# A change to a kernel

A Trainium2 kernel in Tile for eight cores. Each change is traced through the code before it is run; then its result is given, and at the end why.

## The inputs

From the reference program:

~~~python
kernel_name = 'mk_flamingo_gated_d1_seqx_r4_fa72eb'
~~~

The reference program's inputs, by name, type and shape, before any split over the cores:

~~~text
x: bfloat16 [8, 512, 256]
ctx_768: bfloat16 [8, 512, 192]
g_xattn: bfloat16 [1]
g_ffn: bfloat16 [1]
L0_xattn_Wq: bfloat16 [256, 256]
L0_xattn_bq: bfloat16 [256]
L0_xattn_Wk: bfloat16 [192, 256]
L0_xattn_bk: bfloat16 [256]
L0_xattn_Wv: bfloat16 [192, 256]
L0_xattn_bv: bfloat16 [256]
L0_xattn_Wo: bfloat16 [256, 256]
L0_xattn_bo: bfloat16 [256]
L0_ffn_gate_weight: bfloat16 [8, 256]
L0_ffn_w1: bfloat16 [8, 1024, 256]
L0_ffn_b1: bfloat16 [8, 1024]
L0_ffn_w2: bfloat16 [8, 256, 1024]
L0_ffn_b2: bfloat16 [8, 256]
~~~

## The kernel

This version passes the check below.

~~~python
import numpy as np
from contextlib import ExitStack
import concourse.bass as bass
import concourse.tile as tile
from concourse import mybir
from concourse.masks import make_identity
BF = mybir.dt.bfloat16
F32 = mybir.dt.float32
ALU = mybir.AluOpType
ACT = mybir.ActivationFunctionType
CORES = ("core_a", "core_b", "hbm")
GROUPS = [list(range(8))]
NE = 8
KTH = 4 * 256 * 6
ROUNDS = 13
NPRE = 3
def input_shard_spec():
    return {
        "x": (CORES, None, None),
        "ctx_768": (CORES, None, None),
        "L0_ffn_w1": (CORES, None, None),
        "L0_ffn_w2": (CORES, None, None),
    }
LIMIT = (60.0 * 4.0) ** 2
CLAMP = 10000.0
def kernel(tc, ins, outs):
    nc = tc.nc
    V, S, P, T, SY = nc.vector, nc.scalar, nc.gpsimd, nc.tensor, nc.sync
    out = outs[0]
    X = mybir.AxisListType.X
    with tc.sbuf_pool(name="const", bufs=1) as cp, tc.sbuf_pool(name="work", bufs=3) as wp, \
            tc.psum_pool(name="tp", bufs=2) as tp:
        def t1(shape, dt, name):
            return cp.tile(shape, dt, name=name)
        early = ExitStack()
        ap = early.enter_context(tc.sbuf_pool(name="early", bufs=1))
        def t0(shape, dt, name):
            return ap.tile(shape, dt, name=name)
        def ps_tile(shape, dt=F32):
            return tp.tile(shape, dt, name="tps")
        x_sb = t1([128, 4, 256], BF, "x_sb")
        xr = ins["x"][0].rearrange("(t p) c -> p t c", p=128)
        ctx_sb = t0([128, 4, 192], BF, "ctx_sb")
        wk_sb = t0([96, 2, 256], BF, "wk_sb")
        wq_sb = t0([128, 2, 256], BF, "wq_sb")
        wv_sb = t0([96, 2, 256], BF, "wv_sb")
        bias_sb = t1([1, 4, 256], BF, "bias_sb")
        SY.dma_start(out=x_sb[:, 0:2, :], in_=xr[:, 0:2, :])
        S.dma_start(out=ctx_sb[:], in_=ins["ctx_768"][0].rearrange("(t p) c -> p t c", p=128))
        SY.dma_start(out=wk_sb[:], in_=ins["L0_xattn_Wk"].rearrange("(t p) c -> p t c", p=96))
        S.dma_start(out=wq_sb[:], in_=ins["L0_xattn_Wq"].rearrange("(t p) c -> p t c", p=128))
        S.preload_act_table_set("exp_and_others")
        for j, n in enumerate(("q", "k")):
            SY.dma_start(out=bias_sb[:, j, :], in_=ins["L0_xattn_b" + n][None, :])
        SY.dma_start(out=wv_sb[:], in_=ins["L0_xattn_Wv"].rearrange("(t p) c -> p t c", p=96))
        bv_sb = t0([128, 256], BF, "bv_sb")
        SY.dma_start(out=bv_sb[:], in_=ins["L0_xattn_bv"][None, :].to_broadcast([128, 256]))
        SY.dma_start(out=x_sb[:, 2:4, :], in_=xr[:, 2:4, :])
        w1_sb = t0([128, 8, 256], BF, "w1_sb")
        SY.dma_start(out=w1_sb[:], in_=ins["L0_ffn_w1"][0].rearrange("(t p) c -> p t c", p=128))
        w2_sb = t0([128, 2, 1024], BF, "w2_sb")
        SY.dma_start(out=w2_sb[:], in_=ins["L0_ffn_w2"][0].rearrange("(t p) c -> p t c", p=128))
        wo_sb = t1([128, 2, 256], BF, "wo_sb")
        SY.dma_start(out=wo_sb[:], in_=ins["L0_xattn_Wo"].rearrange("(t p) c -> p t c", p=128))
        SY.dma_start(out=bias_sb[:, 3, :], in_=ins["L0_xattn_bo"][None, :])
        g_sb = t1([128, 2], BF, "g_sb")
        SY.dma_start(out=g_sb[:, 0:1], in_=ins["g_xattn"][None, :].to_broadcast([128, 1]))
        SY.dma_start(out=g_sb[:, 1:2], in_=ins["g_ffn"][None, :].to_broadcast([128, 1]))
        gw_sb = t1([8, 256], BF, "gw_sb")
        SY.dma_start(out=gw_sb[:], in_=ins["L0_ffn_gate_weight"][:, :])
        b1_sb = t1([64, 128], BF, "b1_sb")
        SY.dma_start(out=b1_sb[:], in_=ins["L0_ffn_b1"].rearrange("e (t p) -> (e t) p", p=128))
        b2_sb = t1([8, 256], BF, "b2_sb")
        SY.dma_start(out=b2_sb[:], in_=ins["L0_ffn_b2"][:, :])
        ones_bf = t1([128, 512], BF, "ones_bf")
        V.memset(ones_bf[:], 1.0)
        ident = t1([128, 128], BF, "ident")
        make_identity(nc, ident[:])
        def warm(n, rhs):
            ps = ps_tile([128, 512])
            for _ in range(n):
                T.matmul(out=ps[:, 0:rhs.shape[-1]], lhsT=ones_bf[0:rhs.shape[0], 0:128], rhs=rhs, start=True, stop=True)
        wq_p = t0([128, 2, 16, 32], BF, "wq_p")
        wk_p = t0([96, 2, 16, 32], BF, "wk_p")
        V.memset(wk_p[:].bitcast(F32), 0.0)
        V.memset(wq_p[:].bitcast(F32), 0.0)
        b_p = t0([1, 2, 16, 32], BF, "b_p")
        V.memset(b_p[:].bitcast(F32), 0.0)
        nhalf = t1([128, 4], F32, "nhalf")
        V.memset(nhalf[:], -0.5)
        v_aug = t1([128, 4, 16, 32], BF, "v_aug")
        P.memset(v_aug[:, :, :, 16:32], 1.0)
        def ln_stats(src, ts):
            n = len(ts)
            mv = wp.tile([128, 4, 2], F32, name="mv")
            sts = [wp.tile([128, 6], F32, name="st") for _ in ts]
            for st, t in zip(sts, ts):
                V.bn_stats(out=st[:], in_=src[:, t, :])
            for j, st in enumerate(sts):
                V.bn_aggr(out=mv[:, j, :], in_=st[:])
            ve = wp.tile([128, 4], F32, name="ve")
            V.tensor_scalar(out=ve[:, 0:n], in0=mv[:, 0:n, 1], scalar1=1e-5, scalar2=None, op0=ALU.add)
            rs = wp.tile([128, 4], F32, name="rs")
            P.tensor_tensor(out=rs[:, 0:n], in0=ve[:, 0:n], in1=nhalf[:, 0:n], op=ALU.pow)
            return mv, rs
        def ln_apply(src, dst, ts, mv, rs):
            for j, t in enumerate(ts):
                V.tensor_scalar(out=dst[:, t, :], in0=src[:, t, :], scalar1=mv[:, j, 0:1],
                                scalar2=rs[:, j:j + 1], op0=ALU.subtract, op1=ALU.mult)
        def transpose_tokens(src, dst, w, ts, *evacs):
            n = 128 * len(ts)
            ps = ps_tile([128, 2 * n], BF)
            for k in range(2):
                for j, t in enumerate(ts):
                    T.transpose(out=ps[0:w, k * n + 128 * j:k * n + 128 * j + 128], in_=src[:, t, w * k:w * k + w],
                                identity=ident[:])
            d = dst[0:w, :, 128 * ts[0]:128 * ts[0] + n]
            p_ = ps[0:w, :].rearrange("p (k n) -> p k n", k=2)
            if len(evacs) == 2:
                evacs[0](d[:, 0], p_[:, 0])
                evacs[1](d[:, 1], p_[:, 1])
            else:
                evacs[0](d, p_)
        def vcopy(o, i):
            V.tensor_copy(out=o, in_=i)
        def scopy(o, i):
            S.activation(out=o, in_=i, func=ACT.Identity)
        ctxT = t0([96, 2, 512], BF, "ctxT")
        xn = t0([128, 4, 256], BF, "xn")
        xnT = t0([128, 2, 512], BF, "xnT")
        bT = t1([128, 8], F32, "bT")
        qT = t1([128, 4, 512], BF, "qT")
        kT = t1([128, 4, 512], BF, "kT")
        def pad(wp_, w_):
            V.tensor_copy(out=wp_[:, :, :, 0:16], in_=w_[:].rearrange("p k (h d) -> p k h d", d=16))
        def bias_pad():
            V.tensor_copy(out=b_p[:, :, :, 0:16], in_=bias_sb[:, 0:2, :].rearrange("p k (h d) -> p k h d", d=16))
        def bias_columns():
            psb = ps_tile([128, 8])
            for j in range(8):
                T.matmul(out=psb[:, j:j + 1],
                         lhsT=b_p[0:1, j // 4, 4 * (j % 4):4 * (j % 4) + 4, :].rearrange("p h d -> p (h d)"),
                         rhs=ones_bf[0:1, 0:1], start=True, stop=True)
            V.tensor_copy(out=bT[:], in_=psb[:])
        def badd(eng, o, i, b):
            if eng is S:
                S.activation(out=o, in_=i, func=ACT.Identity, bias=b)
            else:
                V.tensor_scalar(out=o, in0=i, scalar1=b, scalar2=None, op0=ALU.add)
        def k_group(g, eng):
            ps = ps_tile([128, 512])
            for k in range(2):
                T.matmul(out=ps[:], lhsT=wk_p[:, k, 4 * g:4 * g + 4, :].rearrange("p h d -> p (h d)"),
                         rhs=ctxT[:, k, :], start=k == 0, stop=k == 1)
            badd(eng, kT[:, g, :], ps[:], bT[:, 4 + g:5 + g])
        def q_group(g, half, eng):
            ps = ps_tile([128, 256])
            for k in range(2):
                T.matmul(out=ps[:], lhsT=wq_p[:, k, 4 * g:4 * g + 4, :].rearrange("p h d -> p (h d)"),
                         rhs=xnT[:, k, 256 * half:256 * half + 256], start=k == 0, stop=k == 1)
            badd(eng, qT[:, g, 256 * half:256 * half + 256], ps[:], bT[:, g:g + 1])
        def v_pair(kp):
            ps = ps_tile([128, 2, 256])
            for u in range(2):
                kt = 2 * kp + u
                for k in range(2):
                    T.matmul(out=ps[:, u, :], lhsT=ctxT[:, k, 128 * kt:128 * kt + 128], rhs=wv_sb[:, k, :],
                             start=k == 0, stop=k == 1)
            for u in range(2):
                V.tensor_tensor(out=v_aug[:, 2 * kp + u, :, 0:16], in0=ps[:, u].rearrange("p (h d) -> p h d", d=16),
                                in1=bv_sb[:].rearrange("p (h d) -> p h d", d=16), op=ALU.add)
        tg = t1([128, 2], F32, "tg")
        onrm = t1([128, 4, 256], BF, "onrm")
        oT = t1([128, 2, 512], BF, "oT")
        def scores(scp, half, g, pair, kp):
            sc = scp.tile([128, 2, 512], F32, name="sc")
            for u in range(2):
                for j in range(2):
                    i = 2 * pair + j
                    kt = 2 * kp + u
                    T.matmul(out=sc[:, j, 256 * u:256 * u + 256],
                             lhsT=kT[32 * i:32 * i + 32, g, 128 * kt:128 * kt + 128],
                             rhs=qT[32 * i:32 * i + 32, g, 256 * half:256 * half + 256],
                             start=True, stop=True, tile_position=(32 * i, 0))
            pr = wp.tile([128, 2, 512], BF, name="pr")
            S.activation(out=pr[:], in_=sc[:], func=ACT.Exp, scale=0.25)
            return pr
        def weighted(pv, pr, half, g, pair, kp):
            for u in range(2):
                for j in range(2):
                    i = 2 * pair + j
                    kt = 2 * kp + u
                    T.matmul(out=pv[32 * i:32 * i + 32, :], lhsT=v_aug[:, kt, 4 * g + i, :],
                             rhs=pr[:, j, 256 * u:256 * u + 256], start=kt == 0, stop=kt == 3,
                             tile_position=(0, 32 * i))
        def unload(pv):
            o_un = wp.tile([128, 256], BF, name="o_un")
            V.tensor_copy(out=o_un[:], in_=pv[:])
            return o_un
        def normalise(o_un, half, g):
            ps = ps_tile([128, 2, 4, 32], BF)
            for t in range(2):
                T.transpose(out=ps[:, t].rearrange("p i d -> p (i d)"), in_=o_un[:, 128 * t:128 * t + 128],
                            identity=ident[:])
            rl = wp.tile([128, 2, 4, 1], F32, name="rl")
            V.reciprocal(out=rl[:], in_=ps[:, :, :, 16:17])
            for t in range(2):
                V.tensor_tensor(out=onrm[:, 2 * half + t, 64 * g:64 * g + 64].rearrange("p (i d) -> p i d", d=16),
                                in0=ps[:, t, :, 0:16], in1=rl[:, t].to_broadcast([128, 4, 16]), op=ALU.mult)
        wmy1 = t1([128, 2, 1024], BF, "wmy1")
        wmy2 = t1([128, 8, 256], BF, "wmy2")
        w1a = t1([128, NE, 2048], BF, "w1a")
        w2a = t1([128, NE, 2048], BF, "w2a")
        def w1_part(k, evac):
            ps = ps_tile([128, 1024], BF)
            for ht in range(8):
                T.transpose(out=ps[:, 128 * ht:128 * ht + 128], in_=w1_sb[:, ht, 128 * k:128 * k + 128],
                            identity=ident[:])
            evac(wmy1[:, k, :], ps[:])
        def w2_part(k, evac):
            ps = ps_tile([128, 1024], BF)
            for ht in range(8):
                T.transpose(out=ps[:, 128 * ht:128 * ht + 128], in_=w2_sb[:, k, 128 * ht:128 * ht + 128],
                            identity=ident[:])
            evac(wmy2[:, :, 128 * k:128 * k + 128], ps[:].rearrange("p (t d) -> p t d", t=8))
        def gather_weights():
            with tc.collective(replica_groups=GROUPS, shared_outs=[w1a[:], w2a[:]], sems=2) as cc:
                cc.remote_dma_broadcast_einops(w1a[:], wmy1[:].rearrange("p k h -> p (k h)"),
                                               remote_sem=cc.sems[0], repeat="R p f -> S p R f")
                cc.remote_dma_broadcast_einops(w2a[:], wmy2[:].rearrange("p k h -> p (k h)"),
                                               remote_sem=cc.sems[1], repeat="R p f -> S p R f")
                cc.wait_inc(cc.sems[0], 16, acquire=[w1a[:]])
                cc.wait_inc(cc.sems[1], 16, acquire=[w2a[:]])
        ident_f = t1([128, 128], F32, "ident_f")
        blk = t1([128, 4], BF, "blk")
        flag = t1([1, 1], mybir.dt.int32, "flag")
        P.memset(blk[:], 0.0)
        for i in range(4):
            P.memset(blk[32 * i:32 * i + 32, i:i + 1], 1.0)
        sq = [ap.tile([128, 4, 512], BF, name="sq%d" % a) for a in range(2)]
        nm = t1([128, 2, 16], F32, "nm")
        mq = t1([16, 2], F32, "mq")
        okh = t1([16, 1], BF, "okh")
        def squares(a, g):
            src = (kT, qT)[a]
            P.tensor_tensor(out=sq[a][:, g], in0=src[:, g], in1=src[:, g], op=ALU.mult)
        def norms(a):
            nrm = ps_tile([128, 4, 16])
            for g in range(4):
                for t in range(4):
                    T.matmul(out=nrm[:, t, 4 * g:4 * g + 4], lhsT=sq[a][:, g, 128 * t:128 * t + 128],
                             rhs=blk[:], start=True, stop=True)
            V.tensor_reduce(out=nm[:, a], in_=nrm[:].rearrange("p t h -> p h t"), axis=X, op=ALU.max)
        def norm_max():
            nmt = ps_tile([16, 2, 128])
            for a in range(2):
                T.transpose(out=nmt[:, a, :], in_=nm[:, a, :], identity=ident_f[:])
            V.tensor_reduce(out=mq[:], in_=nmt[:], axis=X, op=ALU.max)
            V.tensor_scalar(out=okh[:], in0=mq[:, 0:1], scalar1=mq[:, 1:2], scalar2=LIMIT, op0=ALU.mult,
                            op1=ALU.is_le)
        def set_flag():
            okc = ps_tile([1, 1])
            T.matmul(out=okc[:], lhsT=okh[:], rhs=ones_bf[0:16, 0:1], start=True, stop=True)
            V.tensor_scalar(out=flag[:], in0=okc[:], scalar1=15.5, scalar2=None, op0=ALU.is_lt)
        def safe_attention(sp):
            qf = qT[:].rearrange("p g q -> p (g q)")
            kf = kT[:].rearrange("p g q -> p (g q)")
            of = onrm[:].rearrange("p t c -> p (t c)")
            vf = v_aug[:].rearrange("p t h d -> p t (h d)")
            with tc.For_i(0, 4, 1) as g:
                k_t = sp.tile([128, 512], BF, name="k_t")
                V.tensor_copy(out=k_t[:], in_=kf[:, bass.ds(g * 512, 512)])
                v_t = sp.tile([128, 4, 128], BF, name="v_t")
                V.tensor_copy(out=v_t[:], in_=vf[:, :, bass.ds(g * 128, 128)])
                with tc.For_i(0, 4, 1) as qt:
                    q_t = sp.tile([128, 128], BF, name="q_t")
                    V.tensor_copy(out=q_t[:], in_=qf[:, bass.ds(g * 512 + qt * 128, 128)])
                    o_t = sp.tile([128, 64], BF, name="o_t")
                    for i in range(4):
                        ss = ps_tile([128, 512])
                        T.matmul(out=ss[:], lhsT=q_t[32 * i:32 * i + 16, :], rhs=k_t[32 * i:32 * i + 16, :],
                                 start=True, stop=True, tile_position=(32 * i, 0))
                        sv = sp.tile([128, 512], F32, name="sv")
                        V.tensor_scalar(out=sv[:], in0=ss[:], scalar1=0.25, scalar2=CLAMP, op0=ALU.mult, op1=ALU.min)
                        V.tensor_scalar(out=sv[:], in0=sv[:], scalar1=-CLAMP, scalar2=None, op0=ALU.max)
                        m = sp.tile([128, 1], F32, name="m")
                        V.tensor_reduce(out=m[:], in_=sv[:], axis=X, op=ALU.max)
                        V.tensor_scalar(out=m[:], in0=m[:], scalar1=-1.0, scalar2=None, op0=ALU.mult)
                        pe = sp.tile([128, 512], BF, name="pe")
                        l = sp.tile([128, 1], F32, name="l")
                        S.activation(out=pe[:], in_=sv[:], func=ACT.Exp, bias=m[:], accum_out=l[:])
                        V.reciprocal(out=l[:], in_=l[:])
                        pt = ps_tile([128, 512], BF)
                        for kt in range(4):
                            T.transpose(out=pt[:, 128 * kt:128 * kt + 128], in_=pe[:, 128 * kt:128 * kt + 128],
                                        identity=ident[:])
                        pts = sp.tile([128, 512], BF, name="pts")
                        V.tensor_copy(out=pts[:], in_=pt[:])
                        ov = ps_tile([128, 16])
                        for kt in range(4):
                            T.matmul(out=ov[:], lhsT=pts[:, 128 * kt:128 * kt + 128],
                                     rhs=v_t[:, kt, 32 * i:32 * i + 16], start=kt == 0, stop=kt == 3)
                        V.tensor_scalar(out=o_t[:, 16 * i:16 * i + 16], in0=ov[:], scalar1=l[:], scalar2=None,
                                        op0=ALU.mult)
                    V.tensor_copy(out=of[:, bass.ds(qt * 256 + g * 64, 64)], in_=o_t[:])
        x1 = t1([128, 4, 256], F32, "x1")
        x2n = t1([128, 4, 256], BF, "x2n")
        x2T = t1([128, 2, 512], BF, "x2T")
        lg = t1([128, 4, 8], F32, "lg")
        lgt = t1([128, 4, 8], F32, "lgt")
        gwT = t1([128, 2, 8], BF, "gwT")
        def finish_steps(half):
            ts = (2 * half, 2 * half + 1)
            transpose_tokens(onrm, oT, 128, ts, vcopy)
            yield
            for t in ts:
                ps = ps_tile([128, 256])
                T.matmul(out=ps[:], lhsT=ones_bf[0:1, 0:128], rhs=bias_sb[:, 3, :], start=True, stop=False)
                for k in range(2):
                    T.matmul(out=ps[:], lhsT=oT[:, k, 128 * t:128 * t + 128], rhs=wo_sb[:, k, :],
                             start=False, stop=k == 1)
                V.scalar_tensor_tensor(out=x1[:, t, :], in0=ps[:], scalar=tg[:, 0:1], in1=x_sb[:, t, :],
                                       op0=ALU.mult, op1=ALU.add)
            mr = ln_stats(x1, ts)
            yield
            ln_apply(x1, x2n, ts, *mr)
            yield
            transpose_tokens(x2n, x2T, 128, ts, vcopy)
            yield
            ps = ps_tile([128, 2, 8])
            for j, t in enumerate(ts):
                for k in range(2):
                    T.matmul(out=ps[:, j, :], lhsT=x2T[:, k, 128 * t:128 * t + 128], rhs=gwT[:, k, :],
                             start=k == 0, stop=k == 1)
            V.tensor_copy(out=lg[:, ts[0]:ts[0] + 2, :], in_=ps[:])
            V.tensor_scalar(out=lgt[:, ts[0]:ts[0] + 2, :], in0=ps[:], scalar1=tg[:, 1:2], scalar2=None, op0=ALU.mult)
        def finish_half(half):
            for _ in finish_steps(half):
                pass
        b1T = t1([128, 64], F32, "b1T")
        def small_transposes():
            ps = ps_tile([128, 64], BF)
            T.transpose(out=ps[:], in_=b1_sb[:], identity=ident[0:64, 0:64])
            V.tensor_copy(out=b1T[:], in_=ps[:])
            ps = ps_tile([128, 2, 8], BF)
            for k in range(2):
                T.transpose(out=ps[:, k, :], in_=gw_sb[:, 128 * k:128 * k + 128], identity=ident[0:8, 0:8])
            V.tensor_copy(out=gwT[:], in_=ps[:])
        hpre = [t1([128, 8, 256], BF, "hpre%d" % e) for e in range(NPRE)]
        def pre_step(e, hp_):
            ps = ps_tile([128, 2, 256])
            for u in range(2):
                ht = 2 * hp_ + u
                for k in range(2):
                    T.matmul(out=ps[:, u, :], lhsT=w1a[:, e, 1024 * k + 128 * ht:1024 * k + 128 * ht + 128],
                             rhs=x2T[:, k, 0:256], start=k == 0, stop=k == 1)
            V.tensor_tensor(out=hpre[e][:, 2 * hp_:2 * hp_ + 2, :], in0=ps[:],
                            in1=b1T[:, 8 * e + 2 * hp_:8 * e + 2 * hp_ + 2].unsqueeze(2).to_broadcast([128, 2, 256]),
                            op=ALU.add)
        ET = mybir.EngineType
        with tc.psum_pool(name="sc", bufs=2) as scp, tc.psum_pool(name="pv", bufs=2) as pvp, \
                tc.manual_schedule(engines={ET.PE, ET.DVE, ET.Activation}):
            warm(9, ones_bf[:])
            mr0 = ln_stats(x_sb, (0, 1))
            pad(wq_p, wq_sb)
            transpose_tokens(ctx_sb, ctxT, 96, range(4), scopy, scopy)
            ln_apply(x_sb, xn, (0, 1), *mr0)
            pad(wk_p, wk_sb)
            bias_pad()
            warm(1, ones_bf[:])
            bias_columns()
            transpose_tokens(xn, xnT, 128, (0, 1), vcopy)
            k_group(0, S)
            q_group(0, 0, V)
            units = [(half, g, pair, kp) for half in range(2) for g in range(4) for pair in range(2) for kp in range(2)]
            prs = [scores(scp, *units[0])]
            v_pair(0)
            prs.append(scores(scp, *units[1]))
            v_pair(1)
            fin = finish_steps(0)
            mr1 = []
            fills = {
                0: [lambda: k_group(1, V), lambda: q_group(1, 0, V)],
                1: [lambda: w1_part(0, vcopy)],
                2: [lambda: w1_part(1, vcopy), lambda: mr1.append(ln_stats(x_sb, (2, 3)))],
                4: [lambda: k_group(2, V), lambda: q_group(2, 0, V)],
                5: [lambda: w2_part(0, vcopy)],
                6: [lambda: w2_part(1, vcopy), gather_weights],
                7: [lambda: ln_apply(x_sb, xn, (2, 3), *mr1[0])],
                8: [lambda: k_group(3, V), lambda: q_group(3, 0, V)],
                9: [lambda: transpose_tokens(xn, xnT, 128, (2, 3), vcopy)],
                10: [lambda: q_group(0, 1, V), lambda: q_group(1, 1, V)],
                11: [lambda: q_group(2, 1, V)],
                12: [lambda: q_group(3, 1, V), lambda: [squares(a, g) for a in range(2) for g in range(4)]],
                13: [lambda: V.tensor_copy(out=ident_f[:], in_=ident[:]),
                     lambda: S.activation(out=tg[:], in_=g_sb[:], func=ACT.Tanh), small_transposes],
                16: [lambda: next(fin)],
                17: [lambda: next(fin)],
                18: [lambda: norms(0)],
                19: [lambda: next(fin)],
                20: [lambda: next(fin)],
                21: [lambda: next(fin, None)],
                22: [lambda: norms(1)],
                24: [norm_max],
                26: [set_flag],
            }
            pre = [lambda e=e, h=h: pre_step(e, h) for e in range(NPRE) for h in range(4)]
            for n, u in enumerate(units):
                half, g, pair, kp = u
                if pair == 0 and kp == 0:
                    pv = pvp.tile([128, 256], F32, name="pv")
                weighted(pv, prs[n], *u)
                if n + 2 < len(units):
                    prs.append(scores(scp, *units[n + 2]))
                if pair == 1 and kp == 1:
                    o_un = unload(pv)
                    normalise(o_un, half, g)
                for f in fills.get(n, ()):
                    f()
                if n < 21:
                    warm(1, ones_bf[:, 0:256])
                if n >= 21 and pre:
                    pre.pop(0)()
            for f in pre:
                f()
        early.close()
        bad = nc.values_load(flag[0:1, 0:1], min_val=0, max_val=1)
        with tc.If(bad != 0, preferred_fallthrough_block=False):
            with tc.sbuf_pool(name="safe", bufs=2) as sp:
                safe_attention(sp)
            finish_half(0)
            for e in range(NPRE):
                for h in range(4):
                    pre_step(e, h)
        finish_half(1)
        lall = t1([128, 8, 32], F32, "lall")
        with tc.collective(replica_groups=GROUPS, shared_outs=[lall[:]], sems=1) as cc:
            cc.remote_dma_broadcast_einops(lall[:], lg[:].rearrange("p t e -> p (t e)"),
                                           remote_sem=cc.sems[0], repeat="R p f -> S p R f")
            cc.wait_inc(cc.sems[0], 16, acquire=[lall[:]])
        E0 = 5
        mask = t1([128, 4, 8], F32, "mask")
        gates = t1([128, 4, 8], F32, "gates")
        gates_bf = t1([128, 4, 8], BF, "gates_bf")
        acc = x1
        ysave = t1([128, E0, 4, 256], BF, "ysave")
        res = t1([128, 4, 256], BF, "res")
        every_t = [cp.tile([128, 8, 256], BF, name="every%d" % i) for i in range(4)]
        with tc.psum_pool(name="hps", bufs=4, reuse_waits="tile") as hp, \
                tc.psum_pool(name="yps", bufs=2, reuse_waits="tile") as yp, \
                tc.sbuf_pool(name="hsb", bufs=4) as hsb:
            def h_step(e, ht, hT, lo, n):
                ps = hp.tile([128, 512], F32, name="hps")
                for k in range(2):
                    T.matmul(out=ps[:, 0:n], lhsT=w1a[:, e, 1024 * k + 128 * ht:1024 * k + 128 * ht + 128],
                             rhs=x2T[:, k, lo:lo + n], start=k == 0, stop=k == 1)
                S.activation(out=hT[:, ht, lo:lo + n], in_=ps[:, 0:n], func=ACT.Gelu_apprx_tanh,
                             bias=b1T[:, 8 * e + ht:8 * e + ht + 1])
            def y_steps(e, hT, tts=(0, 1)):
                for tt in tts:
                    ps = yp.tile([128, 2, 256], F32, name="yps")
                    for t_ in range(2):
                        t = 2 * tt + t_
                        for ht in range(8):
                            T.matmul(out=ps[:, t_, :], lhsT=hT[:, ht, 128 * t:128 * t + 128],
                                     rhs=w2a[:, e, 256 * ht:256 * ht + 256], start=ht == 0, stop=ht == 7)
                            if ht % 4 == 3:
                                yield
                        if e < E0:
                            V.tensor_scalar(out=ysave[:, e, t, :], in0=ps[:, t_, :], scalar1=lgt[:, t, e:e + 1],
                                            scalar2=None, op0=ALU.mult)
                        else:
                            dst = res if e == NE - 1 else acc
                            V.scalar_tensor_tensor(out=dst[:, t, :], in0=ps[:, t_, :], scalar=gates[:, t, e:e + 1],
                                                   in1=acc[:, t, :], op0=ALU.mult, op1=ALU.add)
                            for s in {5: (0, 1, 2), 6: (3, 4), 7: ()}[e]:
                                V.scalar_tensor_tensor(out=acc[:, t, :], in0=ysave[:, s, t, :],
                                                       scalar=mask[:, t, s:s + 1], in1=acc[:, t, :],
                                                       op0=ALU.mult, op1=ALU.add)
            hTs = {}
            def hidden(e, lo, n, ys=()):
                ys = iter(ys)
                if e not in hTs:
                    hTs[e] = hsb.tile([128, 8, 512], BF, name="hT")
                for ht in range(8):
                    h_step(e, ht, hTs[e], lo, n)
                    next(ys, None)
                for _ in ys:
                    pass
            def outputs(e, tts):
                for _ in y_steps(e, hTs[e], tts):
                    pass
            for e in range(NPRE):
                hTs[e] = hsb.tile([128, 8, 512], BF, name="hT")
                S.activation(out=hTs[e][:, :, 0:256], in_=hpre[e][:], func=ACT.Gelu_apprx_tanh)
            hidden(NPRE, 0, 256, y_steps(0, hTs[0], (0,)))
            for e in range(1, NPRE):
                outputs(e, (0,))
            hidden(0, 256, 256, y_steps(NPRE, hTs[NPRE], (0,)))
            for e in range(1, NPRE + 1):
                hidden(e, 256, 256, y_steps(e - 1, hTs[e - 1], (1,)))
            hidden(NPRE + 1, 0, 512, y_steps(NPRE, hTs[NPRE], (1,)))
            lflat = lall[:].rearrange("p r f -> p (r f)")
            mx = t1([128, 1], F32, "mx")
            V.tensor_reduce(out=mx[:], in_=lflat, axis=X, op=ALU.max, apply_absolute_value=True)
            psm = ps_tile([1, 128])
            T.transpose(out=psm[:], in_=mx[:], identity=ident_f[:])
            mrow = t1([1, 1], F32, "mrow")
            V.tensor_reduce(out=mrow[:], in_=psm[:], axis=X, op=ALU.max)
            ones_f = t1([1, 128], F32, "ones_f")
            V.memset(ones_f[:], 1.0)
            psm2 = ps_tile([128, 1])
            T.matmul(out=psm2[:], lhsT=ones_f[:], rhs=mrow[:], start=True, stop=True)
            lo = t1([128, 1], F32, "lo")
            V.tensor_scalar(out=lo[:], in0=psm2[:], scalar1=-1.0, scalar2=None, op0=ALU.mult)
            steps = t1([128, ROUNDS, 3], F32, "steps")
            for r in range(ROUNDS):
                for j in range(3):
                    P.memset(steps[:, r, j:j + 1], -2.0 * (j + 1) * 4.0 ** -(r + 1))
            offs = t1([128, ROUNDS, 3], F32, "offs")
            V.tensor_scalar(out=offs[:], in0=steps[:], scalar1=lo[:], scalar2=None, op0=ALU.mult)
            for r in range(ROUNDS):
                th = wp.tile([128, 3], F32, name="th")
                V.tensor_scalar(out=th[:], in0=offs[:, r, :], scalar1=lo[:], scalar2=None, op0=ALU.add)
                cnt = wp.tile([128, 3], BF, name="cnt")
                for j in range(3):
                    junk = wp.tile([128, 256], BF, name="junk")
                    V.tensor_scalar(out=junk[:], in0=lflat, scalar1=th[:, j:j + 1], scalar2=0.0,
                                    op0=ALU.is_lt, op1=ALU.add, accum_out=cnt[:, j:j + 1])
                pc = ps_tile([128, 3])
                T.matmul(out=pc[:], lhsT=ones_bf[:, 0:128], rhs=cnt[:], start=True, stop=True)
                sg = wp.tile([128, 3], F32, name="sg")
                sm = wp.tile([128, 1], F32, name="sm")
                V.tensor_scalar(out=sg[:], in0=pc[:], scalar1=KTH - 0.5, scalar2=0.0, op0=ALU.is_lt, op1=ALU.add,
                                accum_out=sm[:])
                lo2 = wp.tile([128, 1], F32, name="lo2")
                V.scalar_tensor_tensor(out=lo2[:], in0=sm[:], scalar=offs[:, r, 0:1], in1=lo[:],
                                       op0=ALU.mult, op1=ALU.add)
                lo = lo2
            V.tensor_scalar(out=mask[:], in0=lg[:], scalar1=lo[:], scalar2=None, op0=ALU.is_ge)
            V.tensor_tensor(out=gates[:], in0=lgt[:], in1=mask[:], op=ALU.mult)
            V.tensor_copy(out=gates_bf[:], in_=gates[:])
            gT = t1([8, 4, 128], BF, "gT")
            psg = ps_tile([8, 4, 128], BF)
            for t in range(4):
                T.transpose(out=psg[:, t, :], in_=gates_bf[:, t, :], identity=ident[:])
            V.tensor_copy(out=gT[:], in_=psg[:])
            for t in range(4):
                ps = ps_tile([128, 256])
                T.matmul(out=ps[:], lhsT=gT[:, t, :], rhs=b2_sb[:], start=True, stop=True)
                V.tensor_tensor(out=acc[:, t, :], in0=ps[:], in1=x1[:, t, :], op=ALU.add)
            for e in range(NPRE + 1, NE - 1):
                hidden(e + 1, 0, 512, y_steps(e, hTs[e], (0,) if e == NE - 2 else (0, 1)))
            for e, tt in ((7, 0), (6, 1), (7, 1)):
                outputs(e, (tt,))
            with tc.collective(replica_groups=GROUPS, shared_outs=[e_[:] for e_ in every_t], sems=4) as cc:
                for i in range(4):
                    cc.remote_dma_broadcast_einops(every_t[i][:], res[:, i, :],
                                                   remote_sem=cc.sems[i], repeat="R p f -> S p R f")
                for i in range(4):
                    cc.wait_inc(cc.sems[i], 16, acquire=[every_t[i][:]])
            for t in range(4):
                eng = SY if t % 2 == 0 else S
                eng.dma_start(out=out.rearrange("r (t p) d -> t p r d", p=128)[t], in_=every_t[t][:])
~~~

## The check

Each version is built for the chip and then run in the instruction-level simulator with its race detector on. The run must end, and the outputs must be finite and agree with the reference within bounds. A version can fail by a data race, a semaphore race, a deadlock, NaN or inf, wrong values, a read of memory that it has not written, or a refusal by the build. The simulator fills memory that was never written with NaN and refuses most reads of bytes that still belong to an earlier tile. Tile gives a tile its slot at its first write; tiles of one tag take their slots in the order in which the code first writes them, while other ready work may be reordered; a deadlock over slots is found when the kernel is built.

## Change 1, to the kernel above

~~~diff
--- before.py
+++ after.py
@@ -29,7 +29,7 @@
     out = outs[0]
     X = mybir.AxisListType.X
     with tc.sbuf_pool(name="const", bufs=1) as cp, tc.sbuf_pool(name="work", bufs=3) as wp, \
-            tc.psum_pool(name="tp", bufs=2) as tp:
+            tc.psum_pool(name="tp", bufs=3) as tp:
         def t1(shape, dt, name):
             return cp.tile(shape, dt, name=name)
         early = ExitStack()
@@ -172,30 +172,26 @@
         tg = t1([128, 2], F32, "tg")
         onrm = t1([128, 4, 256], BF, "onrm")
         oT = t1([128, 2, 512], BF, "oT")
-        def scores(scp, half, g, pair, kp):
+        def scores(scp, half, g, kt, fill):
             sc = scp.tile([128, 2, 512], F32, name="sc")
-            for u in range(2):
-                for j in range(2):
-                    i = 2 * pair + j
-                    kt = 2 * kp + u
-                    T.matmul(out=sc[:, j, 256 * u:256 * u + 256],
-                             lhsT=kT[32 * i:32 * i + 32, g, 128 * kt:128 * kt + 128],
-                             rhs=qT[32 * i:32 * i + 32, g, 256 * half:256 * half + 256],
-                             start=True, stop=True, tile_position=(32 * i, 0))
+            if fill:
+                T.matmul(out=sc[:, 0, 0:fill], lhsT=ones_bf[:, 0:128], rhs=ones_bf[:, 0:fill], start=True, stop=True)
+            for i in range(4):
+                T.matmul(out=sc[:, i % 2, 256 * (i // 2):256 * (i // 2) + 256],
+                         lhsT=kT[32 * i:32 * i + 32, g, 128 * kt:128 * kt + 128],
+                         rhs=qT[32 * i:32 * i + 32, g, 256 * half:256 * half + 256],
+                         start=True, stop=True, tile_position=(32 * i, 0))
             pr = wp.tile([128, 2, 512], BF, name="pr")
             S.activation(out=pr[:], in_=sc[:], func=ACT.Exp, scale=0.25)
             return pr
-        def weighted(pv, pr, half, g, pair, kp):
-            for u in range(2):
-                for j in range(2):
-                    i = 2 * pair + j
-                    kt = 2 * kp + u
-                    T.matmul(out=pv[32 * i:32 * i + 32, :], lhsT=v_aug[:, kt, 4 * g + i, :],
-                             rhs=pr[:, j, 256 * u:256 * u + 256], start=kt == 0, stop=kt == 3,
-                             tile_position=(0, 32 * i))
+        def weighted(pv, pr, half, g, kt):
+            for i in range(4):
+                T.matmul(out=pv[32 * i:32 * i + 32, :], lhsT=v_aug[:, kt, 4 * g + i, :],
+                         rhs=pr[:, i % 2, 256 * (i // 2):256 * (i // 2) + 256], start=kt == 0, stop=kt == 3,
+                         tile_position=(0, 32 * i))
         def unload(pv):
             o_un = wp.tile([128, 256], BF, name="o_un")
-            V.tensor_copy(out=o_un[:], in_=pv[:])
+            V.tensor_copy(out=o_un[:], in_=pv)
             return o_un
         def normalise(o_un, half, g):
             ps = ps_tile([128, 2, 4, 32], BF)
@@ -358,7 +354,7 @@
                             in1=b1T[:, 8 * e + 2 * hp_:8 * e + 2 * hp_ + 2].unsqueeze(2).to_broadcast([128, 2, 256]),
                             op=ALU.add)
         ET = mybir.EngineType
-        with tc.psum_pool(name="sc", bufs=2) as scp, tc.psum_pool(name="pv", bufs=2) as pvp, \
+        with tc.psum_pool(name="sc", bufs=2) as scp, tc.psum_pool(name="pv", bufs=1) as pvp, \
                 tc.manual_schedule(engines={ET.PE, ET.DVE, ET.Activation}):
             warm(9, ones_bf[:])
             mr0 = ln_stats(x_sb, (0, 1))
@@ -372,10 +368,10 @@
             transpose_tokens(xn, xnT, 128, (0, 1), vcopy)
             k_group(0, S)
             q_group(0, 0, V)
-            units = [(half, g, pair, kp) for half in range(2) for g in range(4) for pair in range(2) for kp in range(2)]
-            prs = [scores(scp, *units[0])]
+            units = [(half, g, kt) for half in range(2) for g in range(4) for kt in range(4)]
+            prs = [scores(scp, *units[0], 0)]
             v_pair(0)
-            prs.append(scores(scp, *units[1]))
+            prs.append(scores(scp, *units[1], 0))
             v_pair(1)
             fin = finish_steps(0)
             mr1 = []
@@ -394,33 +390,36 @@
                 12: [lambda: q_group(3, 1, V), lambda: [squares(a, g) for a in range(2) for g in range(4)]],
                 13: [lambda: V.tensor_copy(out=ident_f[:], in_=ident[:]),
                      lambda: S.activation(out=tg[:], in_=g_sb[:], func=ACT.Tanh), small_transposes],
-                16: [lambda: next(fin)],
                 17: [lambda: next(fin)],
-                18: [lambda: norms(0)],
-                19: [lambda: next(fin)],
+                18: [lambda: next(fin)],
+                19: [lambda: norms(0)],
                 20: [lambda: next(fin)],
-                21: [lambda: next(fin, None)],
-                22: [lambda: norms(1)],
+                21: [lambda: next(fin)],
+                22: [lambda: next(fin, None)],
+                23: [lambda: norms(1)],
                 24: [norm_max],
                 26: [set_flag],
             }
             pre = [lambda e=e, h=h: pre_step(e, h) for e in range(NPRE) for h in range(4)]
+            late = []
+            pvs = pvp.tile([128, 2, 256], F32, name="pv")
             for n, u in enumerate(units):
-                half, g, pair, kp = u
-                if pair == 0 and kp == 0:
-                    pv = pvp.tile([128, 256], F32, name="pv")
-                weighted(pv, prs[n], *u)
+                half, g, kt = u
+                weighted(pvs[:, g % 2], prs[n], *u)
                 if n + 2 < len(units):
-                    prs.append(scores(scp, *units[n + 2]))
-                if pair == 1 and kp == 1:
-                    o_un = unload(pv)
-                    normalise(o_un, half, g)
+                    prs.append(scores(scp, *units[n + 2], 256 if n < 20 else 0))
+                for f in late:
+                    f()
+                late = []
+                if kt == 3:
+                    o_un = unload(pvs[:, g % 2])
+                    late.append(lambda o=o_un, h=half, g_=g: normalise(o, h, g_))
                 for f in fills.get(n, ()):
                     f()
-                if n < 21:
-                    warm(1, ones_bf[:, 0:256])
-                if n >= 21 and pre:
+                if n >= 22 and pre:
                     pre.pop(0)()
+            for f in late:
+                f()
             for f in pre:
                 f()
         early.close()
@@ -446,7 +445,7 @@
         ysave = t1([128, E0, 4, 256], BF, "ysave")
         res = t1([128, 4, 256], BF, "res")
         every_t = [cp.tile([128, 8, 256], BF, name="every%d" % i) for i in range(4)]
-        with tc.psum_pool(name="hps", bufs=4, reuse_waits="tile") as hp, \
+        with tc.psum_pool(name="hps", bufs=3, reuse_waits="tile") as hp, \
                 tc.psum_pool(name="yps", bufs=2, reuse_waits="tile") as yp, \
                 tc.sbuf_pool(name="hsb", bufs=4) as hsb:
             def h_step(e, ht, hT, lo, n):
~~~

### Trace

1. Hunks, in order.
- `tp` pool: 2 → 3 buffers of tag `tps` (PSUM).
- `scores`: one call now covers four heads at one `kt`, where it covered two heads at two `kt`. An optional `fill` matmul goes first into `sc[:, 0, 0:fill]`. The bank index becomes `i % 2`, the column half `i // 2`.
- `weighted`: same regrouping. `unload` takes an access pattern.
- `pv` pool: 2 → 1 buffer. One tile `pvs` of `[128, 2, 256]` F32 holds both parities of `g`.
- `units` becomes (half, g, kt). `normalise` is deferred through `late`. `fills` from 16 on shift by one, `warm` in the loop is gone, `pre` starts at 22.
- `hps` pool: 4 → 3.

2. PSUM space. Every `tps` tile is at most 2 KiB: `[128, 512]` F32 is 2048 bytes, and `[128, 2 * n]` BF at n = 512 is 2048. So `tp` takes 3 banks. `sc` is 2·512·4 = 4096 bytes, 2 banks, times 2 buffers = 4. `pvs` is 2·256·4 = 2048 bytes, 1 bank. 3 + 4 + 1 = 8. Later, 3 (`tp`) + 3 (`hps`) + 2 (`yps`) = 8. Both fit exactly.

3. Unit indices. Unit n has half = n // 16, g = (n // 4) % 4, kt = n % 4, for 32 units as before. Iteration n issues the scores of unit n + 2. Unit 4 (g = 1) is scored at n = 2, and `k_group(1, V)` ran at n = 0. Unit 8 is scored at n = 6, with its fill at 4; unit 12 at n = 10, with its fill at 8. Unit 16 (half 1, g = 0) is scored at n = 14, and `q_group(0, 1, V)` ran at n = 10. Unit 28 is scored at n = 26, and `q_group(3, 1, V)` ran at 12. `v_pair(0)` and `v_pair(1)` both precede the loop, so kt = 0..3 of `v_aug` exist at units 0 to 3. No early read.

4. Does `pr` still pair with `weighted`? Writing puts head i at `[:, i % 2, 256 * (i // 2) ...]`: 0 → (0, 0), 1 → (1, 0), 2 → (0, 256), 3 → (1, 256). Reading uses the same expressions. All 1024 columns are written before `S.activation` reads `sc`. The values agree.

5. `pvs` and its written-bits. At n = 0, g = 0: four matmuls with `start=kt == 0` write quadrants 0..3, columns 0:256. kt = 1, 2, 3 accumulate. At n = 3, `unload(pvs[:, 0])` is emitted. At n = 4, g = 1 starts in columns 256:512 of the same bank. Its start clears the bits of columns 0:256 too. Does that harm g = 0? Its last accumulation was at n = 3, and the Trainium skill's PSUM page says only bits are cleared, not data. At n = 8, g = 2 overwrites columns 0:256 with its own start. No two groups of different `g` are open together.

6. Can the DVE read in `unload` meet the matmuls of unit 4 in the same bank? They are one tensor and two engines on one bank; the dependency tracker serialises same-bank pairs within a tensor, so the matmul waits for the copy. The four matmuls inside `weighted` use `tile_position=(0, 32 * i)` and partitions 32i..32i+31: different column tiles on disjoint partitions of one bank, which that page allows. Closed; only overlap is lost.

7. Deferred `normalise`. For half 0, g = 3, `unload` is at n = 15 and `normalise` in `late` at n = 16. The first `next(fin)`, which transposes `onrm`, is now at n = 17. The lambda binds `o`, `h`, `g_` by default, so no late binding. The last one (n = 31) runs after the loop, before `finish_half(1)`. `o_un` has three slots and at most one waits.

8. `fin` and `pre`. Nexts: 17 transpose, 18 projection, 20 `ln_apply`, 21 `x2T`, 22 `lg`. Four yields give five nexts, the fifth being `next(fin, None)`. `pre` starts at n = 22 after `x2T` at 21. `pre` pops 10 of 12 in the loop; the other two follow. `norms(1)` at 23 precedes `norm_max` at 24, and `set_flag` at 26. Closed.

9. `scores` on TensorE, bank by bank. Each `sc[:, j, :]` is 512 F32, one whole bank. The old lines had `i = 2 * pair + j` written to `sc[:, j, ...]`: inside one tile, bank 0 got only row tile 2·pair and bank 1 only row tile 2·pair + 1; the two `u` writes in a bank came from the same row tile.

10. The new order for unit 0: i = 0 at `tile_position=(0, 0)` to bank 0, columns 0:256; i = 1 at (32, 0) to bank 1, columns 0:256; i = 2 at (64, 0) to bank 0, columns 256:512; i = 3 at (96, 0) to bank 1, columns 256:512. Each lhsT is 32 rows by 128 columns, so each output covers all 128 partitions, all four quadrants. Rows 0–31 and rows 64–95 of the array therefore both write bank 0, and rows 32–63 and 96–127 both write bank 1.

11. Does anything keep i = 0 and i = 2 apart? Both are PE instructions from one queue, with no wait between them; the same-tensor tracking gives two TensorE instructions queue order only. The skill's TensorE page measures matmuls on distinct row groups starting about 4 ns apart. With N = 256 columns one matmul streams over 100 ns even warm, so i = 2 starts while i = 0 is still writing. The i = 1 matmul between them is concurrent too and gives no separation.

12. Do disjoint columns save it? The PSUM page states that different row tiles cannot access one bank at the same time, that software must synchronise them, and that the collision is by bank × quadrant rather than address: an error at four or more fp32 columns per matmul. Here there are 256 columns. The two halves of one bank do not help.

13. Does the `fill` matmul separate them? It is issued before i = 0 and uses all 128 rows, so it shares rows with every head; it is not between i = 0 and i = 2. Units 0 and 1 have fill 0 anyway. The fill values in columns 0:256 are overwritten by i = 0 with `start=True`, so values are not hurt. The conflict remains in every unit.

14. Remaining places. `safe_attention` gives each head its own `ss`, with reads between. `hps` with three slots is written and read per `h_step`, so a slot frees after each activation; no cycle. `pr` has three slots: unit n + 2 is written after `weighted` of n - 1 was issued, so the order closes.

15. Weighing. Indices, space, bits and slots close. The one fault is the pair of row tiles per bank in `scores`, first met at unit 0 with i = 0 and i = 2, and present whatever the schedule since these PE matmuls follow each other. Numbers computed in order would still be right, so the expected form is a reported PSUM bank conflict. Some doubt remains whether the detector covers two writes of the same engine.

Verdict before the run: it fails with a data race (chance of passing: 27 in 100).

### Result

The version failed with a data race.

~~~text
concourse.bass_interp.WorkerRaceCondition: Worker process crashed during simulation: 1 (exit code 1), 2 (exit code 1), 3 (exit code 1), 4 (exit code 1), 5 (exit code 1), 6 (exit code 1), 7 (exit code 1), 8 (exit code 1)
Worker 1 raised bass_rust.PsumBankConflict: PSUM bank conflict (core 0): PE WRITE(sc_263) and the earlier PE WRITE(sc_263) both use PSUM bank 3, partitions 0-31, and nothing orders them: the earlier instruction is PE instruction #70 and engine PE is only synchronized with PE instructions through #68. PSUM collision: two Tensor Engine matmuls from different row tiles (stationary operands at SBUF partitions 0 and 64, tiling mode 32x128) write the same PSUM bank quadrant (partitions 0-127 and 0-127) without ordering. The PE array runs different row tiles of one tiling mode concurrently; on trn2 t [cut]
Prior Instruction I-264 :  PE Matmult wait:S[DVE_88]>=19 out=[dt.float32@sc_263_set:[[1024, 128], [1, 256]]] in=[dt.bfloat16@qT_160_set:[[2048, 32], [1, 256]], dt.bfloat16@kT_161_set:[[2048, 32], [1, 128]]] start_tensor_calc=True stop_tensor_calc=True tile_size=(32, 128) tile_position=(0, 0) ldweights=False  layer=timed_kernel
Current Instruction I-266 :  PE Matmult out=[dt.float32@sc_263_set+256:[[1024, 128], [1, 256]]] in=[dt.bfloat16@qT_160_set+131072:[[2048, 32], [1, 256]], dt.bfloat16@kT_161_set+131072:[[2048, 32], [1, 128]]] start_tensor_calc=True stop_tensor_calc=True tile_size=(32, 128) tile_position=(64, 0) ldweights=False  layer=timed_kernel
Prior Instruction Traceback:
File "kernel.py", line 372, in kernel
prs = [scores(scp, *units[0], 0)]
File "kernel.py", line 180, in scores
T.matmul(out=sc[:, i % 2, 256 * (i // 2):256 * (i // 2) + 256],
~~~

## Trying a fix

Steps 9 to 12 found this. The message names their first case: I-264 at tile_position=(0, 0) and I-266 at (64, 0) both write PSUM bank 3 of sc_263, PE being synchronized only through #68. A repair must give each of the four row tiles its own bank within the four banks available.

~~~diff
--- before.py
+++ after.py
@@ -173,20 +173,20 @@
         onrm = t1([128, 4, 256], BF, "onrm")
         oT = t1([128, 2, 512], BF, "oT")
-        def scores(scp, half, g, kt, fill):
-            sc = scp.tile([128, 2, 512], F32, name="sc")
+        def scores(sc, half, g, kt, fill):
+            c = 256 * (kt % 2)
             if fill:
-                T.matmul(out=sc[:, 0, 0:fill], lhsT=ones_bf[:, 0:128], rhs=ones_bf[:, 0:fill], start=True, stop=True)
+                T.matmul(out=sc[:, 0, c:c + fill], lhsT=ones_bf[:, 0:128], rhs=ones_bf[:, 0:fill], start=True, stop=True)
             for i in range(4):
-                T.matmul(out=sc[:, i % 2, 256 * (i // 2):256 * (i // 2) + 256],
+                T.matmul(out=sc[:, i, c:c + 256],
                          lhsT=kT[32 * i:32 * i + 32, g, 128 * kt:128 * kt + 128],
                          rhs=qT[32 * i:32 * i + 32, g, 256 * half:256 * half + 256],
                          start=True, stop=True, tile_position=(32 * i, 0))
-            pr = wp.tile([128, 2, 512], BF, name="pr")
-            S.activation(out=pr[:], in_=sc[:], func=ACT.Exp, scale=0.25)
+            pr = wp.tile([128, 4, 256], BF, name="pr")
+            S.activation(out=pr[:], in_=sc[:, :, c:c + 256], func=ACT.Exp, scale=0.25)
             return pr
         def weighted(pv, pr, half, g, kt):
             for i in range(4):
                 T.matmul(out=pv[32 * i:32 * i + 32, :], lhsT=v_aug[:, kt, 4 * g + i, :],
-                         rhs=pr[:, i % 2, 256 * (i // 2):256 * (i // 2) + 256], start=kt == 0, stop=kt == 3,
+                         rhs=pr[:, i, :], start=kt == 0, stop=kt == 3,
                          tile_position=(0, 32 * i))
         def unload(pv):
@@ -355,5 +355,5 @@
                             op=ALU.add)
         ET = mybir.EngineType
-        with tc.psum_pool(name="sc", bufs=2) as scp, tc.psum_pool(name="pv", bufs=1) as pvp, \
+        with tc.psum_pool(name="sc", bufs=1) as scp, tc.psum_pool(name="pv", bufs=1) as pvp, \
                 tc.manual_schedule(engines={ET.PE, ET.DVE, ET.Activation}):
             warm(9, ones_bf[:])
@@ -370,7 +370,8 @@
             q_group(0, 0, V)
             units = [(half, g, kt) for half in range(2) for g in range(4) for kt in range(4)]
-            prs = [scores(scp, *units[0], 0)]
+            sc = scp.tile([128, 4, 512], F32, name="sc")
+            prs = [scores(sc, *units[0], 0)]
             v_pair(0)
-            prs.append(scores(scp, *units[1], 0))
+            prs.append(scores(sc, *units[1], 0))
             v_pair(1)
             fin = finish_steps(0)
@@ -408,5 +409,5 @@
                 weighted(pvs[:, g % 2], prs[n], *u)
                 if n + 2 < len(units):
-                    prs.append(scores(scp, *units[n + 2], 256 if n < 20 else 0))
+                    prs.append(scores(sc, *units[n + 2], 256 if n < 20 else 0))
                 for f in late:
                     f()
~~~

Head i now always writes bank i of one four-bank tile, so two row tiles never share a bank; kt parity picks the column half. PSUM stays at 3 + 4 + 1 banks. The new risk is a write of one half beside the Exp read of the other, which same-tensor bank tracking should serialise; the fill matmul still shares bank 0 with head 0 in another tiling mode. Order of issue closes without a cycle, so a pass is likely. Chance of passing: 82 in 100.

The patched version passed the check.

The run confirms that a separate bank per row tile passes the check; the patched version was not run on a chip. The words "A repair must give each of the four row tiles its own bank" are too strict: a wait that orders the two row tiles of one bank would also meet the rule. The patch cures the fault and keeps four heads per `kt`. It gives up the second `sc` buffer: `scores` of one unit now waits for the previous unit's Exp, since both use the same four banks. The pass shows no fault from the fill matmul in bank 0. No other printed place needs mending.

## Why change 1 failed

The deciding rule stands in the message and in the Trainium skill's PSUM page: two matmuls from different row tiles of one tiling mode may not write one bank × quadrant together, and software must order them; queue order does not.

Before the change, one call gave each bank a single row tile, written twice. Another pair of heads could reach that bank only in a later use of the slot, after the Exp had read it.

A chip would be harmed: the PSUM page measures error 1004 at four or more fp32 columns per matmul, and these have 256.

The trace in hindsight. Steps 10 to 12 decided it.

Step 1 overstates in "`fills` from 16 on shift by one": the entries from 16 to 22 move by one, while `norm_max` at 24 and `set_flag` at 26 stay, as step 8 has them.

Step 6 leaned on the builder's same-tensor tracking for `unload` against unit 4. The first run stopped before that; the patched version leaves those lines as they were and passed. The patch leans on the same tracking for the Exp beside the next unit's scores. The doubt in step 15, whether the detector covers "two writes of the same engine", is settled: it does.

The patched version showed no second fault.

To carry over. When row-tiled matmuls are regrouped, list for each PSUM bank × quadrant which row tiles write it; two different ones of one tiling mode need a wait or an explicit drain that orders them, or separate banks, even with disjoint columns.
